# A change to a kernel

A Trainium2 kernel in raw Bass. Each change is traced through the code before it is run; then its result is given, and at the end why.

## The inputs

From the reference program:

~~~python
kernel_name = 'mk_gnn_preln_d4_gnn_r32_810ac8'
~~~

The reference program's inputs, by name, type and shape:

~~~text
x: float32 [3125, 64]
src: int32 [103125]
dst: int32 [103125]
edge_attr_64: float32 [103125, 64]
edge_attr_8: float32 [103125, 8]
edge_weight: float32 [103125]
L0_gnn_W: float32 [64, 64]
L0_gnn_a: float32 [1, 128]
L0_gnn_ln_gamma: float32 [64]
L0_gnn_ln_beta: float32 [64]
L1_gnn_Wk1: float32 [64, 64]
L1_gnn_Wk2: float32 [64, 64]
L1_gnn_Wk3: float32 [64, 576]
L1_gnn_Wv1: float32 [64, 64]
L1_gnn_Wv2: float32 [64, 64]
L1_gnn_Wv3: float32 [64, 576]
L1_gnn_W_logit: float32 [128, 4]
L1_gnn_W_out: float32 [576, 64]
L2_gnn_W: float32 [64, 64]
L2_gnn_a_src: float32 [64]
L2_gnn_a_dst: float32 [64]
L2_gnn_b: float32 [64]
L3_gnn_attn_w: float32 [128]
~~~

## The kernel

This version passes the check below. Parts that the changes do not touch are left out, as marked.

~~~python
from contextlib import ExitStack, contextmanager
import concourse.bass as bass
from concourse import mybir
P = 128
N, D, E = 3125, 64, 103125
NB = -(-N // P)
NP = NB * P
W = 808
K = 4
T = W // K
TW = K * P
S = 8
PAD_SRC, PAD_DST = NP, NP - 1
KG = 8
G, GW = W // KG, KG * P
COLS = 512
NJ = -(-N // COLS)
CROW = 3126
CSIZE = P * NB * CROW
DUMP = NP * N + 1
BEFORE = 2048.0
BIG = 1.0e30
EPS = 1e-5
POOL_COLS = 2560
HEADS = ((0, 10), (10, 28), (28, 46), (46, 64))
ORDER = (0, 2, 1, 3)
HROWS = NP + P
C_ID, C_DUMP, C_SEL, C_NID = 0, P, P + KG, P + KG + 4 * P
C_ALL = C_NID + NB
class Steps:
    def __init__(self, eng, sem):
        self.eng, self.sem, self.n, self.var = eng, sem, 0, None
    def ran(self, ins):
        ins.then_inc(self.sem, 1)
        self.n += 1
    def settle(self):
        if self.var is None:
            if self.n:
                self.eng.wait_ge(self.sem, self.n)
        else:
            self.eng.wait_ge(self.sem, self.var + self.n)
    def do(self, ins):
        self.ran(ins)
        self.settle()
    @contextmanager
    def loop(self, trips, steps):
        n = self.n
        with self.eng.Fori(0, trips) as i:
            self.var = i * steps
            yield i
            assert self.n - n == steps, (self.n - n, steps)
        self.var, self.n = None, n + trips * steps
def build(nc, x_in, src_in, dst_in, dst_before, dst_after, ea64, ea8, ew, w0, a0, gam, bet, wk1, wk2, wk3, wv1, wv2, wv3,
          wlog, wout, w2, a2s, a2d, b2, aw3, const, pair_weights, out):
    F32, BF16, I32 = mybir.dt.float32, mybir.dt.bfloat16, mybir.dt.int32
    ALU, ACT, AX = mybir.AluOpType, mybir.ActivationFunctionType, mybir.AxisListType.X
    c_flat = nc.dram_tensor("c_flat", (CSIZE, 1), F32).ap()
    c_zero_v = c_flat.rearrange("(p b f) o -> p b (f o)", p=P, b=NB)
    c_rows = c_flat[0:NP * N, :].rearrange("(b p f) o -> b p (f o)", b=NB, p=P)
    mask_rows = nc.dram_tensor("mask_rows", (NB, P, N), BF16).ap()
    pair_rows = nc.dram_tensor("pair_rows", (G, GW), F32).ap()
    h_table = nc.dram_tensor("h_table", (HROWS, D), F32).ap()
    xs_dump = nc.dram_tensor("xs_dump", (P, W * D), F32).ap()
    hs_dump = nc.dram_tensor("hs_dump", (T, 3 * D, TW), BF16).ap()
    run_rows = nc.dram_tensor("run_rows", (P * W, D), F32).ap()
    run_v = run_rows.rearrange("(p c) f -> p (c f)", p=P)
    ea64_v = ea64.rearrange("p c f -> p (c f)")
    with ExitStack() as ctx:
        def sb(name, shape, dt=F32):
            return ctx.enter_context(nc.sbuf_tensor(name, shape, dt))
        def sem(name):
            return ctx.enter_context(nc.semaphore(name))
# ... lines 73 to 88 left out
        first_end = sb("first_end", [P, 1], I32)
        end_i = sb("end_i", [P, NB], I32)
        row_i = sb("row_i", [P, NB], I32)
        proj = sb("proj", [P, NB, D + 2])
        main = sb("main", [D, 3, D + 2])
        vrep = sb("vrep", [D, 3, P])
        stat = sb("stat", [P, 4, NB])
        gamb = sb("gamb", [P, D])
        betb = sb("betb", [P, D])
        b2b = sb("b2b", [P, D])
        wtmp = sb("wtmp", [D, 3, D])
        vtmp = sb("vtmp", [D, 2, 2])
        ARENA = 34624
        arena = sb("arena", [P, ARENA])
        firstc = sb("firstc", [P, 2])
        cnt, cnt_in, row_f = (sb(n, [P, NB])[:, :] for n in ("cnt", "cnt_in", "row_f"))
        class Carve:
            def __init__(self):
                self.at = 0
            def __call__(self, cols, dt=F32):
                words = cols if dt in (F32, I32) else -(-cols // 2)
                assert self.at + words <= ARENA, (self.at, words)
                v = arena[:, self.at:self.at + words]
                self.at += words
                return v if dt == F32 else v.bitcast(dt)
        cv = Carve()
        brow = cv(NP)
        ctile = [cv(N) for _ in range(2)]
        stile = [cv(N) for _ in range(2)]
        ptile = [cv(N) for _ in range(2)]
        mask = [cv(N, BF16)[:, 0:N] for _ in range(2)]
        spare = cv(N)
# ... lines 121 to 140 left out
        ht = big_m[0:D, :]
        ctile4 = [*ctile, m_row[:, 0:N], spare]
        unused = big_m.bitcast(BF16)[:, 0:N]
        stile4 = [*stile, spare, m_row[:, 0:N]]
        mask4 = [*mask, *(v.bitcast(BF16)[:, 0:N] for v in ptile)]
        ot = arena[0:D + 1, NP + 2 * N:NP + 2 * N + NP]
        mx = [sb(f"mx{i}", [P, 4]) for i in range(4)]
        slope_score = sb("slope_score", [P, NB])
# ... lines 149 to 165 left out
        def stage():
            c = Carve()
            c.at = stage_at
            return c
# ... lines 170 to 216 left out
        ps = [ctx.enter_context(nc.psum_tensor(f"ps{i}", [P, COLS], F32)) for i in range(8)]
        phase = sem("phase")
        pe_go, pool_go, dve_go = sem("pe_go"), sem("pool_go"), sem("dve_go")
        dve_steps = sem("dve_steps")
        loaded, wloaded, consts = sem("loaded"), sem("wloaded"), sem("consts")
        setup_d, setup_p, setup_a = sem("setup_d"), sem("setup_p"), sem("setup_a")
        c_zeroed, pairs_out = sem("c_zeroed"), sem("pairs_out")
        fb_in = [sem(f"fb_in{i}") for i in range(2)]
        group_ready, scattered = sem("group_ready"), sem("scattered")
        row_found = [sem(f"row_found{i}") for i in range(4)]
        row_counted = sem("row_counted")
        rows_ready = sem("rows_ready")
        ln_var, ln_std, h_ready = sem("ln_var"), sem("ln_std"), sem("h_ready")
        ht_ps, ht_sb = sem("ht_ps"), sem("ht_sb")
        proj_ps, proj_sb, brow_ps, brow_sb = sem("proj_ps"), sem("proj_sb"), sem("brow_ps"), sem("brow_sb")
        c_in = [sem(f"c_in{i}") for i in range(2)]
        c4_in = [sem(f"c4_in{i}") for i in range(4)]
        mask_in = [sem(f"mask_in{i}") for i in range(4)]
        mask_out = [sem(f"mask_out{i}") for i in range(2)]
        row_maxed, bias_ready, scored = sem("row_maxed"), sem("bias_ready"), sem("scored")
        sp_go = sem("sp_go")
        masked, maxed = sem("masked"), sem("maxed")
        arg_ready, clamped, exp_ready, p_ready, pv_done = (
            sem("arg_ready"), sem("clamped"), sem("exp_ready"), sem("p_ready"), sem("pv_done"))
        mt_ps, mt_sb, diag_sb, mrow_ps, mrow_sb = (
            sem("mt_ps"), sem("mt_sb"), sem("diag_sb"), sem("mrow_ps"), sem("mrow_sb"))
        ot_sb, agg_ps = sem("ot_sb"), sem("agg_ps")
        act_q, act_a = sem("act_q"), sem("act_a")
        table_out = sem("table_out")
        ea_in = [sem(f"ea_in{i}") for i in range(2)]
        gathered = [sem(f"gathered{i}") for i in range(2)]
        xs_out = [sem(f"xs_out{i}") for i in range(2)]
        hs_out = [sem(f"hs_out{i}") for i in range(2)]
        tr_ps, eat_sb, u_ready, ut_ps, ut_sb = (
            sem("tr_ps"), sem("eat_sb"), sem("u_ready"), sem("ut_ps"), sem("ut_sb"))
        idx_ready = sem("idx_ready")
        sh_ready, hs_ready = sem("sh_ready"), sem("hs_ready")
        h1_ps, h1_sb, h2k_ps, h2v_ps, h2k_sb, h2v_sb = (
            sem("h1_ps"), sem("h1_sb"), sem("h2k_ps"), sem("h2v_ps"), sem("h2k_sb"), sem("h2v_sb"))
# ... lines 256 to 271 left out
        def barrier(eng, k):
            eng.drain().then_inc(phase, 1)
            eng.wait_ge(phase, 5 * k)
        def at(sem_, value, eng):
            if not (isinstance(value, int) and value <= 0):
                eng.wait_ge(sem_, value)
        def fence(eng, go):
            eng.sem_inc(go, 1)
        block = ctx.enter_context(nc.Block())
        def by_four(loop, first, last, body):
            n = (last - first) // 4
            with loop(n) as i:
                for j in range(first, first + 4):
                    body(i * 4 + j, j % 4, i + j // 4, i * 2 + j // 2)
            for b in range(first + 4 * n, last):
                body(b, b % 4, b // 4, b // 2)
        @block.sync
        def _(sp):
# ... lines 290 to 315 left out
            sp.wait_ge(pairs_out, 16)
            def load_group(g, par, turn):
                if turn is not None:
                    sp.wait_ge(group_ready, turn)
                sp.dma_start(fb[par], pair_rows[bass.ds(g, 1), :].to_broadcast([P, GW])).then_inc(fb_in[par], 16)
            load_group(0, 0, None)
            load_group(1, 1, None)
# ... lines 323 to 326 left out
            barrier(sp, 1)
            def load_pass(rows, tiles, arrived, used, base):
                n = len(tiles)
                def one(b, r, quarter=None, half=None):
                    if not (isinstance(b, int) and b < n):
                        sp.wait_ge(used, b + (base + 1 - n))
                        if not isinstance(b, int):
                            fence(sp, sp_go)
                    sp.dma_start(tiles[r % n], rows[bass.ds(b, 1), :, :].rearrange("o p f -> (o p) f")).then_inc(arrived[r % n], 16)
                for b in range(n):
                    one(b, b)
                by_four(lambda m: sp.Fori(0, m), n, NB, one)
            def load4(b, r):
                sp.dma_start(ctile4[r % 4], c_rows[bass.ds(b, 1), :, :].rearrange("o p f -> (o p) f")).then_inc(c4_in[r % 4], 16)
            def store_mask(b, r):
                sp.wait_ge(masked, b + 1)
                if not isinstance(b, int):
                    fence(sp, sp_go)
                sp.dma_start(mask_rows[bass.ds(b, 1), :, :].rearrange("o p f -> (o p) f"), mask[r % 2]).then_inc(mask_out[r % 2], 16)
            def turn4(b, r, quarter, half):
                store_mask(b, r)
                sp.wait_ge(p_ready, b - 1)
                if not isinstance(b, int):
                    fence(sp, sp_go)
                load4(b + 2, r + 2)
# ... lines 352 to 379 left out
            for s_ in range(S):
                half = s_ % 2
                sp.dma_start(wo[s_ // 2][half * D:(half + 1) * D, :], wout_v[s_]).then_inc(wloaded, 16)
            def p1_load(t, par):
                sp.dma_start(ea[par], ea64_v[:, bass.ds(t * (K * D), K * D)]).then_inc(ea_in[par], 16)
            def p1_stores(t, par, xs_n, h2_n):
                if xs_n is not None:
                    sp.wait_ge(gathered[par], xs_n)
                    sp.dma_start(xs_dump[:, bass.ds(t * (K * D), K * D)], xs[par]).then_inc(xs_out[par], 16)
                if h2_n is not None:
                    sp.wait_ge(hs_ready, t)
                    sp.dma_start(hs_dump[bass.ds(t - 1, 1), :, :].rearrange("o (k d) n -> (o d) k n", k=3), hs[1 - par][0:D, :, :]).then_inc(hs_out[1 - par], 16)
            full = 2 * K * 16
            p1_load(0, 0)
# ... lines 394 to 416 left out
            def p2_rows(t, par):
                sp.dma_start(xs2[par], xs_dump[:, bass.ds(t * (K * D), K * D)]).then_inc(tile_in[par], 16)
            def p2_hidden(t, par):
                for k in range(2):
                    sp.dma_start(hv[par][k], hs_dump[bass.ds(t, 1), k * D:k * D + P, :].rearrange("o p f -> (o p) f")).then_inc(hidden_in[par], 16)
            def p2_store(t, par):
                sp.wait_ge(run_sb, t + 1)
                sp.dma_start(run_v[:, bass.ds(t * (K * D), K * D)], run[par]).then_inc(run_out[par], 16)
            def p2_turn(t, par, store=True, rows=True):
                sp.wait_ge(y_ps, t * 5 - 5)
                p2_hidden(t, par)
                if store:
                    p2_store(t - 3, 1 - par)
                if rows:
                    sp.wait_ge(xa_sb, t)
                    p2_rows(t + 1, 1 - par)
# ... lines 433 to 450 left out
            for k, layer in enumerate((2, 3)):
                load_pass(mask_rows, mask4, mask_in, maxed, NB * k)
                load_pass(c_rows, ctile, c_in, p_ready, NB * (1 + k))
                barrier(sp, 9 + k)
            sp.wait_ge(x_ready, 1)
# ... lines 456 to 459 left out
        def _(pool):
            pool.wait_ge(rows_ready, 1)
            for b in range(NB):
                if b >= 4:
                    pool.wait_ge(row_counted, b - 3)
                pool.indirect_dma_start(out=found[b % 4], out_offset=None, in_=dst_in,
                                        in_offset=bass.IndirectOffsetOnAxis(ap=row_i[:, b:b + 1], axis=0)).then_inc(row_found[b % 4], 16)
            pool.wait_ge(c_zeroed, 16 * NB)
            def scatter(g, par):
                pool.wait_ge(group_ready, g + 1)
                if not isinstance(g, int):
                    fence(pool, pool_go)
                for k in range(KG):
                    pool.indirect_dma_start(out=c_flat, out_offset=bass.IndirectOffsetOnAxis(ap=cidx[par][:, k:k + 1], axis=0),
                                            in_=count[par][:, k:k + 1], in_offset=None,
                                            compute_op=ALU.add, oob_is_err=True).then_inc(scattered, 16)
                pool.wait_ge(scattered, (g + 1) * (16 * KG))
            with pool.Fori(0, (G - 1) // 2) as i:
                scatter(i * 2, 0)
                scatter(i * 2 + 1, 1)
            scatter(G - 1, 0)
            barrier(pool, 1)
            def clamp(tiles, base, cols):
                def body(b, r, quarter, half):
                    pool.wait_ge(arg_ready, b + (base + 1))
                    if not isinstance(b, int):
                        fence(pool, pool_go)
                    tile = tiles[r % len(tiles)][:, 0:cols]
                    pool.tensor_scalar(tile, tile, 0.0, None, ALU.min).then_inc(clamped, 1)
                by_four(lambda n: pool.Fori(0, n), 0, NB, body)
            clamp(stile, 0, N)
            barrier(pool, 2)
            barrier(pool, 3)
            for v in (w1[0], w1[1], w2kk, w2v, k3[4], wo[4], wo[5], sht[0], sht[1]):
                z = pool.memset(v, 0.0)
            z.then_inc(setup_p, 1)
            def p1_gather(t, par, n):
                if n is not None:
                    pool.wait_ge(xs_out[par], n * 16)
                    pool.wait_ge(u_ready, t - 1)
                pool.wait_ge(idx_ready, t + 1)
                if not isinstance(t, int):
                    fence(pool, pool_go)
                for k in range(2 * K):
                    to = (xs, xd)[k // K][par]
                    pool.indirect_dma_start(out=to[:, (k % K) * D:(k % K + 1) * D], out_offset=None, in_=h_table,
                                            in_offset=bass.IndirectOffsetOnAxis(ap=gidx[par][:, k:k + 1], axis=0)).then_inc(gathered[par], 16)
            p1_gather(0, 0, None)
            p1_gather(1, 1, None)
            with pool.Fori(0, (T - 2) // 2) as i:
                for r in range(2):
                    p1_gather(i * 2 + (2 + r), r, i + 1)
# ... lines 512 to 517 left out
            def p2_xa(t, par, n):
                pool.wait_ge(tile_in[par], n)
                if not (isinstance(t, int) and t < 2):
                    pool.wait_ge(xa_ps, t - 1)
                    fence(pool, pool_go)
                pool.tensor_copy(out=shcur[par][:, :, :], in_=split[:, bass.ds(t * K, K), :])
                ac = logit[:, bass.ds(t * K, K), :]
                o = xa[par].rearrange("p (c o f) -> p c o f", c=K, o=2)
                i0 = xs2[par].rearrange("p (c o f) -> p c o f", c=K, o=1)
                for hd, (lo, hi) in enumerate(HEADS):
                    for half in range(2):
                        pool.tensor_tensor(o[:, :, half, lo:hi], i0[:, :, 0, lo:hi], ac[:, :, hd:hd + 1].to_broadcast([P, K, hi - lo]), ALU.mult)
                pool.tensor_tensor(x0[par].rearrange("p (c f) -> p c f", c=K), i0[:, :, 0, :], ac[:, :, 0:1].to_broadcast([P, K, D]), ALU.mult).then_inc(xa_sb, 1)
            p2_xa(0, 0, 16)
            p2_xa(1, 1, 16)
            with pool.Fori(0, (T - 2) // 2) as i:
                for r in range(2):
                    p2_xa(i * 2 + (2 + r), r, i * 16 + 32)
            barrier(pool, 7)
            pool.wait_ge(chain_d, 14)
            pool.indirect_dma_start(out=run_rows, out_offset=bass.IndirectOffsetOnAxis(ap=first_end[:, 0:1], axis=0),
                                    in_=carryc[:, :], in_offset=None, compute_op=ALU.add, oob_is_err=True).then_inc(carry_out, 16)
            pool.wait_ge(carry_out, 16)
            for b in range(NB):
                pool.indirect_dma_start(out=got[:, b, :], out_offset=None, in_=run_rows,
                                        in_offset=bass.IndirectOffsetOnAxis(ap=end_i[:, b:b + 1], axis=0)).then_inc(sums_in, 16)
            barrier(pool, 8)
            for k in range(2):
                clamp(stile4, NB * (1 + k), POOL_COLS)
                barrier(pool, 9 + k)
        @block.tensor
        def _(pe):
            pe.wait_ge(consts, 32)
            pe.wait_ge(setup_d, 4)
            pe.matmul(ps[0][:, 0:P], ones[:, :], diag0, start=True, stop=True).then_inc(setup_a, 1)
            pe.wait_ge(wloaded, 16 * 11)
            for k in range(2):
                last = pe.transpose(ps[1 + k][0:D, 0:D], wtmp[:, k, :], ident[0:D, 0:D])
            last.then_inc(setup_a, 1)
            pe.wait_ge(setup_d, 5)
            pe.matmul(ps[3][0:D, 0:2], wtmp[:, 0, :], vtmp[:, 0, :], start=True, stop=True)
            pe.matmul(ps[4][0:D, 0:2], wtmp[:, 2, :], vtmp[:, 1, :], start=True, stop=True).then_inc(setup_a, 1)
            pe.wait_ge(setup_d, 6)
            def node_stage(k, layer):
# ... lines 562 to 572 left out
                for j in range(NJ):
                    if j == 4:
                        pe.wait_ge(proj_sb, 4 * (k + 1))
                    n = min(COLS, NP - j * COLS)
                    pe.matmul(ps[(4 + j) % 8][:, 0:n], vrep[:, k, :], ht[:, j * COLS:j * COLS + n], start=True, stop=True).then_inc(brow_ps, 1)
            def sums(base, rows):
                def body(b, par, i):
                    pe.wait_ge(p_ready, b + (base + 1))
                    if not isinstance(b, int):
                        fence(pe, pe_go)
                    for j in range(NJ):
                        n = min(COLS, N - j * COLS)
                        last = pe.matmul(ps[j][0:rows, 0:n], lw[par][:, 0:rows], ptile[par][:, j * COLS:j * COLS + n],
                                         start=isinstance(b, int) and b == 0, stop=isinstance(b, int) and b == NB - 1)
                    last.then_inc(pv_done, 1)
                body(0, 0, 0)
                with pe.Fori(0, (NB - 3) // 2) as i:
# ... lines 590 to 593 left out
            def back(k, rows):
                pe.wait_ge(ot_sb, NJ * (k + 1))
                pe.wait_ge(ot_clear, k + 1)
                for b in range(NB):
                    last = pe.transpose(ps[b // 7][:, (b % 7) * rows:(b % 7 + 1) * rows], ot[0:rows, b * P:(b + 1) * P], ident[0:rows, 0:rows])
                    if b % 7 == 6 or b == NB - 1:
                        last.then_inc(agg_ps, 1)
# ... lines 601 to 607 left out
            def p1(t, par, front, heavy, late, n):
                q = 1 - par
                wait = lambda s_, v: at(s_, v, pe)
                def guard():
                    if not isinstance(t, int):
                        fence(pe, pe_go)
                def tb(j):
                    wait(bt_sb, (t - 1) * 4 + j - 1)
                    if j == 0:
                        wait(ut_sb, t * 2)
                    guard()
                    pe.matmul(ps[5 + j % 2][:, :], sel[:, j, :], sht[q], start=True, stop=True).then_inc(tb_ps, 1)
                def kmm(j):
                    wait(bt_sb, (t - 1) * 4 + j + 1)
                    guard()
                    last = pe.matmul(ps[7][D:P, :], k3[j], bt[j], start=j == 0, stop=j == 3)
                    if j == 3:
                        last.then_inc(yk_ps, 1)
# ... lines 626 to 628 left out
                if late:
                    wait(prod_sb, t - 1)
                    wait(lg_sb, t - 2)
                    wait(eat_sb, min(t, T) if isinstance(t, int) else t)
                    guard()
                    for c in range(K):
# ... lines 635 to 695 left out
            barrier(pe, 4)
            def flip(n, out_rows, src, cols):
                pe.wait_ge(chain_d, n)
                pe.transpose(out_rows, src, ident[0:cols, 0:cols]).then_inc(chain_p, 1)
            flip(1, ps[0][0:4, 0:P], repl[:, 0:4], P)
            flip(2, ps[1][0:4, 0:P], repl[:, 4:8], P)
# ... lines 702 to 707 left out
            def p2(t, par, front, heavy, late, n=None):
                q = 1 - par
                wait = lambda s_, v: at(s_, v, pe)
                def guard():
                    if not isinstance(t, int):
                        fence(pe, pe_go)
                def tb(j):
                    wait(dt_sb, (t - 1) * 4 + j - 1)
                    guard()
                    pe.matmul(ps[3 + j % 2][:, :], sel[:, j, :], sht2[q], start=True, stop=True).then_inc(tv_ps, 1)
                def y(j):
                    wait(vt_sb, (t - 1) * 5 + j - 1)
                    guard()
                    bank = ps[5 + (j + q) % 2]
                    for k in range(3):
                        if j < 4:
                            last = pe.matmul(bank[:, :], v3[j][k], hv[q][k // 2], start=k == 0, stop=k == 2)
                        else:
                            for half in range(2):
                                last = pe.matmul(bank[half * D:(half + 1) * D, 0:TW // 2], v3[j][k][:, 0:D],
                                                 hv[q][k // 2][:, half * (TW // 2):(half + 1) * (TW // 2)], start=k == 0, stop=k == 2)
                    last.then_inc(y_ps, 1)
                def om(j):
                    if j < 4:
                        half = j % 2 * D
                        return pe.matmul(ps[7][half:half + D, :], wo[j], vt[j], start=j < 2, stop=False)
                    for k in range(2):
                        last = pe.matmul(ps[7][k * D:(k + 1) * D, k * (TW // 2):(k + 1) * (TW // 2)], wo[4 + k], vt[4], start=False, stop=True)
                    return last
# ... lines 737 to 796 left out
            for k, layer in enumerate((2, 3)):
# ... lines 798 to 804 left out
                for j in range(NJ):
                    n = min(COLS, NP - j * COLS)
                    pe.wait_ge(diag_sb, NJ * k + j + 1)
                    pe.matmul(ps[j][:, 0:n], ones[:, :], m_row[:, j * COLS:j * COLS + n], start=True, stop=True).then_inc(mrow_ps, 1)
# ... lines 809 to 813 left out
        def _(act):
            def deviation(n):
                act.wait_ge(ln_var, n)
                act.activation(stat[:, 3, :], stat[:, 2, :], ACT.Sqrt, bias=eps[:, :], scale=1.0 / D).then_inc(ln_std, 1)
            def node_stage(k):
                for j in range(NJ):
                    n = min(COLS, NP - j * COLS)
                    act.wait_ge(ht_ps, NJ * k + j + 1)
                    act.activation(ht[:, j * COLS:j * COLS + n], ps[j][0:D, 0:n], ACT.Copy).then_inc(ht_sb, 1)
                for j in range(NJ):
                    n = min(COLS, NP - j * COLS)
                    act.wait_ge(brow_ps, NJ * k + j + 1)
                    act.activation(brow[:, j * COLS:j * COLS + n], ps[(4 + j) % 8][:, 0:n], ACT.Copy).then_inc(brow_sb, 1)
            def evac(k, rows):
                act.wait_ge(pv_done, NB * (k + 1))
                for j in range(NJ):
                    n = min(COLS, N - j * COLS)
                    act.activation(ot[0:rows, j * COLS:j * COLS + n], ps[j][0:rows, 0:n], ACT.Copy).then_inc(ot_sb, 1)
            deviation(1)
            node_stage(0)
            barrier(act, 1)
            def l0_mask(b, r, quarter, half):
                act.wait_ge(c4_in[r], quarter * 16 + 16)
                if not (isinstance(b, int) and b < 2):
                    act.wait_ge(row_maxed, b - 1)
                    act.wait_ge(mask_out[r % 2], half * 16)
                act.activation(mask[r % 2], ctile4[r], ACT.Relu, bias=big[:, :], scale=-BIG).then_inc(masked, 1)
            def l0_score(b, r):
                act.wait_ge(bias_ready, b + 1)
                at(exp_ready, b - 1, act)
                act.activation(stile[r % 2], brow[:, 0:N], ACT.Identity, bias=mx[r][:, 0:1], scale=0.2).then_inc(scored, 1)
            def l0_exp(b, r):
                act.wait_ge(clamped, b + 1)
                at(pv_done, b - 1, act)
                act.activation(ptile[r % 2], stile[r % 2], ACT.Exp).then_inc(exp_ready, 1)
            def l0_turn(b, r, quarter, half):
                l0_exp(b, r)
                l0_score(b + 2, (r + 2) % 4)
                l0_mask(b + 3, (r + 3) % 4, quarter + (r + 3) // 4, half + (r % 2 + 3) // 2)
            l0_mask(0, 0, 0, 0)
            l0_mask(1, 1, 0, 0)
            l0_score(0, 0)
            l0_mask(2, 2, 0, 1)
            l0_score(1, 1)
            l0_turn(0, 0, 0, 0)
            l0_turn(1, 1, 0, 0)
            by_four(lambda n: act.Fori(0, n), 2, NB - 3, l0_turn)
            l0_exp(NB - 3, (NB - 3) % 4)
            l0_score(NB - 1, (NB - 1) % 4)
# ... lines 863 to 870 left out
            def keep_logits(t):
                at(lg_ps, t - 1, act)
                act.activation(logit[:, bass.ds((t - 2) * K, K), :], ps[0][:, 256:256 + 4 * K].rearrange("p (c h) -> p c h", h=4), ACT.Copy).then_inc(lg_sb, 1)
            def components(t, par):
                at(ut_ps, t - 1, act)
                act.activation(shcur[par][:, :, :], split[:, bass.ds(t * K, K), :], ACT.Copy).then_inc(sh_ready, 1)
            def p1(t, par, late=True, ahead=True):
                wait = lambda s_, v: at(s_, v, act)
                wait(tr_ps, t + 1)
                wait(h1_ps, t - 1)
# ... lines 881 to 917 left out
            def p2(t, par, front, late):
                wait = lambda s_, v: at(s_, v, act)
                if late:
                    wait(msg_ps, t - 1)
# ... lines 922 to 934 left out
            p2(3, 1, True, True)
            with act.Fori(0, (T - 4) // 2) as i:
                for r in range(2):
                    p2(i * 2 + (4 + r), r, True, True)
            p2(T, 0, False, True)
            p2(T + 1, 1, False, True)
            barrier(act, 7)
            barrier(act, 8)
            for k, layer in enumerate((2, 3)):
                deviation(4 + k)
                node_stage(1 + k)
                for j in range(NJ):
                    n = min(COLS, NP - j * COLS)
                    act.wait_ge(mrow_ps, NJ * k + j + 1)
                    act.activation(big_m[:, j * COLS:j * COLS + n], ps[j][:, 0:n], ACT.Copy).then_inc(mrow_sb, 1)
                def score(b, r):
                    act.activation(stile4[r], big_m[:, 0:N], ACT.Identity,
                                   bias=proj[:, bass.ds(b, 1), D:D + 1].rearrange("p b f -> p (b f)")).then_inc(scored, 1)
                def exp(b, r):
                    act.wait_ge(clamped, b + (NB * (1 + k) + 1))
                    at(pv_done, b + (NB * (1 + k) - 1), act)
                    act.activation(ptile[r % 2], stile4[r], ACT.Exp).then_inc(exp_ready, 1)
                def turn(b, r, quarter, half):
                    exp(b, r)
                    act.wait_ge(exp_ready, b + (NB * (1 + k) + 1))
                    score(b + 4, r)
                act.wait_ge(mrow_ready, k + 1)
                for b in range(4):
                    score(b, b)
                by_four(lambda n: act.Fori(0, n), 0, NB - 4, turn)
                for b in range(NB - 4, NB):
                    exp(b, b % 4)
                evac(1 + k, D + 1)
                if layer == 3:
                    act.wait_ge(act_q, 3)
# ... lines 970 to 972 left out
        def _(dve):
            st = Steps(dve, dve_steps)
            do, ran, settle = st.do, st.ran, st.settle
            V = nc.vector
            def signal(s_):
                dve.drain().then_inc(s_, 1)
# ... lines 979 to 1029 left out
            def bc(v):
                return v.rearrange("p (b o) -> p b o", o=1).to_broadcast([P, NB, D])
            def norm(src, dest, n, relu=0):
                do(V.tensor_reduce(out=stat[:, 0, :], in_=src, op=ALU.add, axis=AX))
                do(V.tensor_scalar(stat[:, 1, :], stat[:, 0, :], 1.0 / D, None, ALU.mult))
                do(V.tensor_tensor(dest, src, bc(stat[:, 1, :]), ALU.subtract))
                do(V.tensor_tensor(tmp_n[:, :, :], dest, dest, ALU.mult))
                V.tensor_reduce(out=stat[:, 2, :], in_=tmp_n[:, :, :], op=ALU.add, axis=AX).then_inc(ln_var, 1)
                dve.wait_ge(ln_std, n)
                do(V.reciprocal(out=stat[:, 0, :], in_=stat[:, 3, :]))
                do(V.tensor_tensor(dest, dest, bc(stat[:, 0, :]), ALU.mult))
                if relu:
                    V.tensor_scalar(dest, dest, 0.0, None, ALU.max).then_inc(h_ready, 1)
                    dve.wait_ge(h_ready, relu)
            def node_stage(k, layer):
                norm(x[:, :, :], h[:, :, :], (1, 3, 4, 5)[layer], layer + 1)
                for g in range(4):
                    n = min(7, NB - 7 * g)
                    dve.wait_ge(proj_ps, 4 * k + g + 1)
                    V.tensor_copy(out=proj[:, 7 * g:7 * g + n, :], in_=ps[g][:, 0:n * (D + 2)].rearrange("p (b f) -> p b f", b=n)).then_inc(proj_sb, 1)
                dve.wait_ge(proj_sb, 4 * (k + 1))
                dve.wait_ge(brow_sb, NJ * (k + 1))
            node_stage(0, 0)
            for b in range(NB):
                dve.wait_ge(row_found[b % 4], 16 * (b // 4 + 1))
                ran(V.scalar_tensor_tensor(junk_w, found[b % 4], nid[:, b:b + 1], ones_w, ALU.is_le, ALU.mult, accum_out=cnt_in[:, b:b + 1]))
                settle()
                V.scalar_tensor_tensor(junk_w, found[b % 4], nid[:, b:b + 1], ones_w, ALU.is_equal, ALU.mult, accum_out=exist[:, b:b + 1]).then_inc(row_counted, 1)
                dve.wait_ge(row_counted, b + 1)
            ran(V.tensor_scalar(exist[:, :], exist[:, :], 1.0, None, ALU.min))
            do(V.scalar_tensor_tensor(cnt, row_f, float(W), cnt_in, ALU.mult, ALU.add))
            do(V.tensor_scalar(cnt, cnt, -1.0, 0.0, ALU.add, ALU.max))
            do(V.tensor_copy(out=end_i[:, :], in_=cnt))
            def group(g, par, n):
                dve.wait_ge(fb_in[par], n * 16)
                if not (isinstance(g, int) and g < 2):
                    dve.wait_ge(scattered, (g - 1) * (16 * KG))
                p4 = pairs[:, bass.ds(g * KG, KG)]
                for k in range(KG):
                    ran(V.scalar_tensor_tensor(products[k], fb[par], pairs[:, bass.ds(g * KG + k, 1)], wj[:, k, :],
                                               ALU.is_equal, ALU.mult, accum_out=count[par][:, k:k + 1]))
                ran(V.tensor_tensor(delta, dump, p4, ALU.subtract))
                settle()
                do(V.scalar_tensor_tensor(later, count[par], BEFORE, delta, ALU.is_ge, ALU.mult))
                V.tensor_tensor(cidx[par], later, p4, ALU.add).then_inc(group_ready, 1)
# ... lines 1075 to 1078 left out
            dve.wait_ge(group_ready, 2)
            with st.loop((G - 3) // 2, 2 * (KG + 2)) as i:
                for r in range(2):
                    group(i * 2 + (2 + r), r, i + 2)
                    dve.wait_ge(group_ready, i * 2 + (3 + r))
            group(G - 1, 0, G // 2 + 1)
            barrier(dve, 1)
            def l0_top(b, r, between=None):
                sc = proj[:, bass.ds(b, 1), D:D + 1].rearrange("p b f -> p (b f)")
                dve.wait_ge(masked, b + 1)
                if not isinstance(b, int):
                    fence(dve, dve_go)
                m = mx[r]
                V.tensor_tensor_reduce(out=unused, in0=brow[:, 0:N], in1=mask[r % 2], scale=1.0, scalar=-3.0e38,
                                       op0=ALU.subtract, op1=ALU.max, accum_out=m[:, 0:1]).then_inc(row_maxed, 1)
                if between:
                    between()
                dve.wait_ge(row_maxed, b + 1)
                do(V.tensor_scalar(m[:, 1:2], m[:, 0:1], sc, None, ALU.add))
                do(V.scalar_tensor_tensor(m[:, 2:3], m[:, 1:2], 0.2, m[:, 1:2], ALU.mult, ALU.max))
                ran(V.tensor_scalar(m[:, 1:2], m[:, 2:3], -1.0, sc, ALU.mult, ALU.add))
                V.scalar_tensor_tensor(m[:, 0:1], sc, 0.2, m[:, 2:3], ALU.mult, ALU.subtract).then_inc(bias_ready, 1)
            def l0_mid(b, r):
                dve.wait_ge(scored, b + 1)
                V.scalar_tensor_tensor(stile[r % 2], brow[:, 0:N], mx[r][:, 1:2], stile[r % 2], ALU.add, ALU.max).then_inc(arg_ready, 1)
            def l0_back(b, r):
                at(pv_done, b - 1, dve)
                dve.wait_ge(exp_ready, b + 1)
                m, par = mx[r], r % 2
                ran(V.scalar_tensor_tensor(ptile[par], ptile[par], 1.0, ctile4[r], ALU.mult, ALU.mult, accum_out=m[:, 3:4]))
                settle()
                do(V.tensor_scalar(m[:, 2:3], m[:, 3:4], 0.0, m[:, 3:4], ALU.is_equal, ALU.add))
                do(V.reciprocal(out=m[:, 2:3], in_=m[:, 2:3]))
                V.tensor_scalar(lw[par][:, 0:D], proj[:, bass.ds(b, 1), 0:D].rearrange("p b f -> p (b f)"), m[:, 2:3], None, ALU.mult).then_inc(p_ready, 1)
            def l0_turn(b, r, quarter, half):
                l0_top(b + 2, (r + 2) % 4, lambda: l0_mid(b + 1, (r + 1) % 4))
                l0_back(b, r)
            l0_top(0, 0)
            l0_top(1, 1)
            l0_mid(0, 0)
            l0_turn(0, 0, 0, 0)
            l0_turn(1, 1, 0, 0)
            by_four(lambda n: st.loop(n, 4 * 6), 2, NB - 2, l0_turn)
            l0_mid(NB - 1, (NB - 1) % 4)
            l0_back(NB - 2, (NB - 2) % 4)
            l0_back(NB - 1, (NB - 1) % 4)
            def collect(k, rows):
                for g in range(4):
                    n = min(7, NB - 7 * g)
                    dve.wait_ge(agg_ps, 4 * k + g + 1)
                    ran(V.tensor_copy(out=agg[:, 7 * g:7 * g + n, 0:rows], in_=ps[g][:, 0:n * rows].rearrange("p (b f) -> p b f", b=n)))
                settle()
            def row_bc(v):
                return v.rearrange("p (o f) -> p o f", o=1).to_broadcast([P, NB, D])
            def clear_tail(k):
                dve.wait_ge(pv_done, NB * (k + 1))
                V.memset(ot[:, N:NP], 0.0).then_inc(ot_clear, 1)
            clear_tail(0)
# ... lines 1137 to 1145 left out
            def split_components(n, squared):
                dve.wait_ge(split_in, n)
                if squared:
                    do(V.tensor_tensor(sh, sh, sh, ALU.mult))
                v, r = (a.rearrange("p (c s) -> p c s", s=S) for a in (sh, rest))
                do(V.tensor_copy(out=split[:, :, 0:S], in_=v))
                do(V.tensor_tensor(r, v, split[:, :, 0:S], ALU.subtract))
                do(V.tensor_copy(out=split[:, :, S:2 * S], in_=r))
                do(V.tensor_tensor(split[:, :, 2 * S:3 * S], r, split[:, :, S:2 * S], ALU.subtract))
# ... lines 1155 to 1176 left out
            def both(t, par, n):
                dve.wait_ge(gathered[par], n)
                at(ut_ps, t - 1, dve)
                a, b_ = (v[par].rearrange("p (c o f) -> p c o f", c=K, o=1).to_broadcast([P, K, 2, D]) for v in (xs, xd))
                V.tensor_tensor(u[par].rearrange("p (c o f) -> p c o f", c=K, o=2), a, b_, ALU.mult).then_inc(u_ready, 1)
            def indices(t, par):
                V.tensor_copy(out=gidx[par][:, :], in_=gidx_all[:, bass.ds(t, 1), :].rearrange("p t k -> p (t k)")).then_inc(idx_ready, 1)
            def p1(t, par, n=None, m=None):
                q = 1 - par
                wait = lambda s_, v: at(s_, v, dve)
                def times(j):
                    wait(tb_ps, (t - 1) * 4 + j + 1)
                    wait(h2k_sb, t)
                    wait(yk_ps, t - 1)
                    V.tensor_tensor(bt[j], ps[5 + j % 2][:, :], h2k[q], ALU.mult).then_inc(bt_sb, 1)
# ... lines 1192 to 1228 left out
            def flipped():
                exchange[0] += 1
                signal(chain_d)
                dve.wait_ge(chain_p, exchange[0])
# ... lines 1233 to 1269 left out
            def per_edge(v):
                return v.rearrange("p (c o) -> p c o", o=1).to_broadcast([P, W, 4])
# ... lines 1272 to 1279 left out
            do(V.tensor_tensor(logit, logit, seg, ALU.mult))
            V.tensor_scalar(logit, logit, 0.0, None, ALU.max).then_inc(act_q, 1)
            barrier(dve, 5)
            split_components(48, False)
            barrier(dve, 6)
            do(V.memset(run[1], 0.0))
            def p2(t, par, heavy, late, n):
                q = 1 - par
                wait = lambda s_, v: at(s_, v, dve)
                def rows(j):
                    wait(tv_ps, (t - 1) * 4 + j + 1)
                    wait(xat_sb, t * 2)
                    wait(vt_sb, (t - 1) * 5 + j - 1)
                    V.tensor_tensor(dt_[j % 2], ps[3 + j % 2][:, :], xat[q], ALU.mult).then_inc(dt_sb, 1)
                def values(j):
                    wait(y_ps, (t - 1) * 5 + j + 1)
                    wait(dt_sb, (t - 1) * 4 + min(j, 3) + 1)
                    wait(half_ps if j < 2 else msg_ps, t - 1)
                    if j < 4:
                        V.tensor_tensor(vt[j], ps[5 + (j + q) % 2][:, :], dt_[j % 2], ALU.mult).then_inc(vt_sb, 1)
                    else:
                        V.tensor_tensor(vt[4], ps[5 + q][:, 0:TW // 2], x0t[q], ALU.mult).then_inc(vt_sb, 1)
# ... lines 1302 to 1352 left out
            for k, layer in enumerate((2, 3)):
# ... lines 1354 to 1357 left out
                def score(b):
                    return proj[:, bass.ds(b, 1), D:D + 1].rearrange("p b f -> p (b f)")
                def largest(b, r, quarter, half):
                    dve.wait_ge(mask_in[r], quarter * 16 + (16 + (7 if r == 0 else 6) * 16 * k))
                    at(maxed, b + NB * k, dve)
                    V.scalar_tensor_tensor(big_m[:, 0:N], mask4[r], score(b), big_m[:, 0:N], ALU.subtract, ALU.max,
                                           reverse0=True).then_inc(maxed, 1)
                largest(0, 0, 0, 0)
                by_four(lambda n: dve.Fori(0, n), 1, NB, largest)
                for j in range(NJ):
                    n = min(4, NB - 4 * j)
                    dve.wait_ge(mt_ps, NJ * k + j + 1)
                    V.tensor_reduce(out=mxt[:, 4 * j:4 * j + n], in_=ps[j][:, 0:n * P].rearrange("p (b n) -> p b n", b=n),
                                    op=ALU.max, axis=AX).then_inc(mt_sb, 1)
                for j in range(NJ):
                    n = min(4, NB - 4 * j)
                    dve.wait_ge(mt_sb, NJ * k + j + 1)
                    V.tensor_tensor(m_row[:, 4 * j * P:(4 * j + n) * P].rearrange("p (b n) -> p b n", b=n),
                                    ident.rearrange("p (o n) -> p o n", o=1).to_broadcast([P, n, P]),
                                    mxt[:, 4 * j:4 * j + n].rearrange("p (b o) -> p b o", o=1).to_broadcast([P, n, P]), ALU.mult).then_inc(diag_sb, 1)
                dve.wait_ge(mrow_sb, NJ * (k + 1))
                do(V.tensor_scalar(slope_score[:, :], proj[:, :, D], slope, None, ALU.mult))
                do(V.tensor_tensor(m_row, big_m, brow, ALU.add))
                do(V.scalar_tensor_tensor(m_row, m_row, slope, m_row, ALU.mult, ALU.max))
                do(V.tensor_tensor(big_m, brow, m_row, ALU.subtract))
                do(V.scalar_tensor_tensor(brow, brow, slope, m_row, ALU.mult, ALU.subtract))
                signal(mrow_ready)
                def mid(b, r):
                    dve.wait_ge(scored, b + (NB * (1 + k) + 1))
                    do(V.scalar_tensor_tensor(stile4[r], brow[:, 0:N], slope_score[:, bass.ds(b, 1)], stile4[r], ALU.add, ALU.max))
                    tail = stile4[r][:, POOL_COLS:N]
                    V.tensor_scalar(tail, tail, 0.0, None, ALU.min).then_inc(arg_ready, 1)
                def rear(b, r, half):
                    par = r % 2
                    dve.wait_ge(exp_ready, b + (1 + NB * (1 + k)))
                    dve.wait_ge(c_in[par], half * 16 + (1 + (13 - par) * k) * 16)
                    at(pv_done, b + (NB * (1 + k) - 1), dve)
                    ran(V.tensor_tensor(ptile[par], ptile[par], ctile[par], ALU.mult))
                    V.tensor_scalar(lw[par][:, 0:D], proj[:, bass.ds(b, 1), 0:D].rearrange("p b f -> p (b f)"), 1.0, None, ALU.mult).then_inc(p_ready, 1)
                def turn(b, r, quarter, half):
                    mid(b + 2, (r + 2) % 4)
                    rear(b, r, half)
                mid(0, 0)
                mid(1, 1)
                by_four(lambda n: st.loop(n, 8), 0, NB - 2, turn)
                for b in range(NB - 2, NB):
                    rear(b, b % 4, b // 2)
                clear_tail(1 + k)
                collect(1 + k, D + 1)
                do(V.tensor_scalar(stat[:, 0, :], agg[:, :, D], 1e-9, None, ALU.max))
                do(V.reciprocal(out=stat[:, 1, :], in_=stat[:, 0, :]))
                do(V.tensor_tensor(agg[:, :, 0:D], agg[:, :, 0:D], bc(stat[:, 1, :]), ALU.mult))
                if layer == 2:
                    do(V.tensor_tensor(agg[:, :, 0:D], agg[:, :, 0:D], row_bc(b2b[:, :]), ALU.add))
                    do(V.tensor_scalar(h[:, :, :], agg[:, :, 0:D], 0.3, None, ALU.mult))
                    do(V.tensor_tensor(h[:, :, :], h[:, :, :], agg[:, :, 0:D], ALU.max))
                else:
                    V.tensor_scalar(h[:, :, :], agg[:, :, 0:D], 0.0, None, ALU.min).then_inc(act_q, 1)
                    dve.wait_ge(act_a, 3)
                    do(V.tensor_scalar(tmp_n[:, :, :], tmp_n[:, :, :], -1.0, None, ALU.add))
                    do(V.tensor_scalar(h[:, :, :], agg[:, :, 0:D], 0.0, None, ALU.max))
                    do(V.tensor_tensor(h[:, :, :], h[:, :, :], tmp_n[:, :, :], ALU.add))
                do(V.tensor_tensor(x[:, :, :], x[:, :, :], h[:, :, :], ALU.add))
# ... lines 1421 to 1423 left out
_INPUTS = ("x", "src", "dst", "dst_before", "dst_after", "edge_attr_64", "edge_attr_8", "edge_weight",
# ... lines 1425 to 1428 left out
def kernel(**inputs):
# ... lines 1430 to 1433 left out
    def rows(a, fill, shape):
        a = np.asarray(a)
        full = np.full((P * W,) + a.shape[1:], fill, a.dtype)
        full[:E] = a
        return full.reshape(shape)
# ... lines 1439 to 1461 left out
    for name in _INPUTS:
        a = np.ascontiguousarray(arrays[name])
        feed[f"in_{name}"] = a
        args.append(nc.dram_tensor(f"in_{name}", a.shape, mybir.dt.from_np(a.dtype), kind="ExternalInput").ap())
    out = nc.dram_tensor("out", (N, D), mybir.dt.float32, kind="ExternalOutput").ap()
# ... lines 1467 to 1469 left out
~~~

## The check

Each version is built for the chip and then run in the instruction-level simulator with its race detector on. The run must end, and the outputs must be finite and agree with the reference within bounds. A version can fail by a data race, a semaphore race, a deadlock, NaN or inf, wrong values, a read of memory that it has not written, or a refusal by the build. The simulator fills memory that was never written with NaN and refuses most reads of bytes that still belong to an earlier tile. The race detector takes semaphore waits and drains, with what follows from them, as order. Queue order serves between TensorE's matmuls and transposes, except in the row-tile case below; on another engine it does not order a compute instruction's write after an earlier compute instruction's read, whatever the distance. It also counts as data races, when nothing orders them, two engines on one PSUM bank and 32-partition quadrant, reads included; two matmuls from different row tiles of one tiling mode into one bank and quadrant; and two Pool instructions in which different Q7 cores both read or both write the same 16 partitions, the cores being counted from each operand's start partition. A wait on an engine's compute instruction covers its earlier compute instructions. Most reads of SBUF or PSUM bytes last written under another tensor's name are refused, padding included.

## Change 1, to the kernel above

~~~diff
--- before.py
+++ after.py
@@ -21,7 +21,6 @@
 BEFORE = 2048.0
 BIG = 1.0e30
 EPS = 1e-5
-POOL_COLS = 2560
 HEADS = ((0, 10), (10, 28), (28, 46), (46, 64))
 ORDER = (0, 2, 1, 3)
 HROWS = NP + P
@@ -236,8 +235,8 @@
         row_maxed, bias_ready, scored = sem("row_maxed"), sem("bias_ready"), sem("scored")
         sp_go = sem("sp_go")
         masked, maxed = sem("masked"), sem("maxed")
-        arg_ready, clamped, exp_ready, p_ready, pv_done = (
-            sem("arg_ready"), sem("clamped"), sem("exp_ready"), sem("p_ready"), sem("pv_done"))
+        arg_ready, exp_ready, p_ready, pv_done = (
+            sem("arg_ready"), sem("exp_ready"), sem("p_ready"), sem("pv_done"))
         mt_ps, mt_sb, diag_sb, mrow_ps, mrow_sb = (
             sem("mt_ps"), sem("mt_sb"), sem("diag_sb"), sem("mrow_ps"), sem("mrow_sb"))
         ot_sb, agg_ps = sem("ot_sb"), sem("agg_ps")
@@ -479,15 +478,6 @@
                 scatter(i * 2 + 1, 1)
             scatter(G - 1, 0)
             barrier(pool, 1)
-            def clamp(tiles, base, cols):
-                def body(b, r, quarter, half):
-                    pool.wait_ge(arg_ready, b + (base + 1))
-                    if not isinstance(b, int):
-                        fence(pool, pool_go)
-                    tile = tiles[r % len(tiles)][:, 0:cols]
-                    pool.tensor_scalar(tile, tile, 0.0, None, ALU.min).then_inc(clamped, 1)
-                by_four(lambda n: pool.Fori(0, n), 0, NB, body)
-            clamp(stile, 0, N)
             barrier(pool, 2)
             barrier(pool, 3)
             for v in (w1[0], w1[1], w2kk, w2v, k3[4], wo[4], wo[5], sht[0], sht[1]):
@@ -543,7 +533,6 @@
                                         in_offset=bass.IndirectOffsetOnAxis(ap=end_i[:, b:b + 1], axis=0)).then_inc(sums_in, 16)
             barrier(pool, 8)
             for k in range(2):
-                clamp(stile4, NB * (1 + k), POOL_COLS)
                 barrier(pool, 9 + k)
         @block.tensor
         def _(pe):
@@ -843,7 +832,7 @@
                 at(exp_ready, b - 1, act)
                 act.activation(stile[r % 2], brow[:, 0:N], ACT.Identity, bias=mx[r][:, 0:1], scale=0.2).then_inc(scored, 1)
             def l0_exp(b, r):
-                act.wait_ge(clamped, b + 1)
+                act.wait_ge(arg_ready, b + 1)
                 at(pv_done, b - 1, act)
                 act.activation(ptile[r % 2], stile[r % 2], ACT.Exp).then_inc(exp_ready, 1)
             def l0_turn(b, r, quarter, half):
@@ -951,7 +940,7 @@
                     act.activation(stile4[r], big_m[:, 0:N], ACT.Identity,
                                    bias=proj[:, bass.ds(b, 1), D:D + 1].rearrange("p b f -> p (b f)")).then_inc(scored, 1)
                 def exp(b, r):
-                    act.wait_ge(clamped, b + (NB * (1 + k) + 1))
+                    act.wait_ge(arg_ready, b + (NB * (1 + k) + 1))
                     at(pv_done, b + (NB * (1 + k) - 1), act)
                     act.activation(ptile[r % 2], stile4[r], ACT.Exp).then_inc(exp_ready, 1)
                 def turn(b, r, quarter, half):
@@ -1105,7 +1094,7 @@
                 at(pv_done, b - 1, dve)
                 dve.wait_ge(exp_ready, b + 1)
                 m, par = mx[r], r % 2
-                ran(V.scalar_tensor_tensor(ptile[par], ptile[par], 1.0, ctile4[r], ALU.mult, ALU.mult, accum_out=m[:, 3:4]))
+                ran(V.scalar_tensor_tensor(ptile[par], ptile[par], 1.0, ctile4[r], ALU.min, ALU.mult, accum_out=m[:, 3:4]))
                 settle()
                 do(V.tensor_scalar(m[:, 2:3], m[:, 3:4], 0.0, m[:, 3:4], ALU.is_equal, ALU.add))
                 do(V.reciprocal(out=m[:, 2:3], in_=m[:, 2:3]))
@@ -1384,22 +1373,20 @@
                 signal(mrow_ready)
                 def mid(b, r):
                     dve.wait_ge(scored, b + (NB * (1 + k) + 1))
-                    do(V.scalar_tensor_tensor(stile4[r], brow[:, 0:N], slope_score[:, bass.ds(b, 1)], stile4[r], ALU.add, ALU.max))
-                    tail = stile4[r][:, POOL_COLS:N]
-                    V.tensor_scalar(tail, tail, 0.0, None, ALU.min).then_inc(arg_ready, 1)
+                    V.scalar_tensor_tensor(stile4[r], brow[:, 0:N], slope_score[:, bass.ds(b, 1)], stile4[r], ALU.add, ALU.max).then_inc(arg_ready, 1)
                 def rear(b, r, half):
                     par = r % 2
                     dve.wait_ge(exp_ready, b + (1 + NB * (1 + k)))
                     dve.wait_ge(c_in[par], half * 16 + (1 + (13 - par) * k) * 16)
                     at(pv_done, b + (NB * (1 + k) - 1), dve)
-                    ran(V.tensor_tensor(ptile[par], ptile[par], ctile[par], ALU.mult))
+                    ran(V.scalar_tensor_tensor(ptile[par], ptile[par], 1.0, ctile[par], ALU.min, ALU.mult))
                     V.tensor_scalar(lw[par][:, 0:D], proj[:, bass.ds(b, 1), 0:D].rearrange("p b f -> p (b f)"), 1.0, None, ALU.mult).then_inc(p_ready, 1)
                 def turn(b, r, quarter, half):
                     mid(b + 2, (r + 2) % 4)
                     rear(b, r, half)
                 mid(0, 0)
                 mid(1, 1)
-                by_four(lambda n: st.loop(n, 8), 0, NB - 2, turn)
+                by_four(lambda n: st.loop(n, 4), 0, NB - 2, turn)
                 for b in range(NB - 2, NB):
                     rear(b, b % 4, b // 2)
                 clear_tail(1 + k)
~~~

### Trace

1. The diff in order.
- `POOL_COLS` goes.
- The semaphore `clamped` goes.
- Pool loses `clamp` on `stile` for layer 0 and on `stile4` for layers 2 and 3; its barriers stay.
- ACT's `l0_exp` and `exp` wait on `arg_ready` instead of `clamped`, with the same numbers.
- DVE's `l0_back` multiplies `ptile` by `ctile4` with `ALU.min, ALU.mult` in place of `ALU.mult, ALU.mult`.
- `mid` drops its `do` and the tail minimum; its one instruction raises `arg_ready`.
- `rear` uses `scalar_tensor_tensor` with min against 1.0, then times `ctile[par]`.
- `st.loop(n, 8)` becomes `st.loop(n, 4)`.

2. Names. The printed uses of `clamped` were Pool's increment and ACT's two waits, and all three are handled. `POOL_COLS` was used in Pool's call and in `mid`; both are gone. Lines left out of `kernel` and `segments` cannot be checked for either name.

3. Counts of `arg_ready`. Layer 0 calls `l0_mid` for b = 0, then b+1 for turns b = 0..22, then 24: 25 increments. ACT's last layer-0 wait is 25. For k = 0, `mid(0)` makes 26 and `exp(0)` waits `0 + 25*1 + 1 = 26`. The turns run b = 0..22 and make `mid(2)`..`mid(24)`, which ends at 50, and `exp(24)` waits 50. For k = 1 the range is 51..75. One engine raises it and nothing clears it, so no other increment can meet a wait.

4. Could the shorter chain deadlock? Layer 0, b = 0: ACT scores 0 and 1, then waits `arg_ready >= 1`. DVE's `l0_mid(0)` needs `scored >= 1`, already made. In turn 0 DVE does `l0_top(2)`, with `l0_mid(1)` needing `scored >= 2`, made by `l0_score(1, 1)`; then `l0_back(0)` needs `exp_ready >= 1`. `l0_top(2)` needs `masked >= 3`, and `l0_mask(2, ...)` comes before `l0_score(1, 1)`. In layers 2 and 3 ACT issues four scores up front, `mid(0)` and `mid(1)` run, and `exp(0)` follows. A middle turn b = 10 has `mid(12)` needing `score(12)`, which comes after `exp(8)`; `exp(8)` needs `mid(8)` and PE's sums of tile 6, both behind it. Pool now reaches `barrier(pool, 2)` early, adds one to `phase` and sits at 10. It cannot add again before the rest arrive, so `phase` keeps its meaning.

5. Step accounting. `rear` has one `ran`; `mid` has none. Four bodies make 4, matching `st.loop(n, 4)`. `by_four` over 0..23 gives 5 trips (b = 0..19), static 20, 21, 22, then two rears: 20 + 3 + 2 = 25 steps per layer. `self.n` is set to `n + trips*steps`, so `collect`'s later `settle` waits for the true total. The assertion holds.

6. Does the lost settle in `mid` open a race? It used to retire the previous `rear`'s `ran`. The write of `ptile[par]` is read by PE after `p_ready`, raised by the following `lw` instruction, and a wait on an engine's compute instruction covers its earlier compute instructions. SP reloads `ctile` on `p_ready`, so the new read of `ctile[par]` is covered too. The next overwrite of `lw[par]` waits `pv_done`, which follows PE's wait on `p_ready`.

7. `stile4`. Mid writes tile b after `scored`; ACT reads it after `arg_ready`; `score(b+4, r)` waits `exp_ready >= b + NB*(1+k) + 1`. For b = 0 that is 26, the exp of tile 0 itself. In layer 0, `l0_score(b)` waits `exp_ready >= b-1`, i.e. exp b-2 done on the same parity. DVE's access to that buffer lies before exp b-2 through `arg_ready`. The buffers that alias `m_row` and `spare` have no Pool accessor left. `clear_tail` and `evac` touch `ot`, over `stile`, only after all `pv_done`.

8. Operands. The new `rear` instruction takes two fp32 SBUF tensors on 128 partitions from partition 0, and an immediate 1.0, the form `l0_back` already takes. The output equals `in0` element for element. Nothing lies in PSUM. This is legal.

9. Is the arithmetic the same? For finite exp(s), min(exp(s), 1) equals exp(min(s, 0)). The question is what s may be now that nothing bounds it before Exp. Take layer 0 for a row with no edge: `mask` is Relu(-1e30*0 + `big`), where the tile `big` is filled in an unprinted line, likely with `BIG`, 1e30. `l0_top` then gives m0 = brow - 1e30, about -1e30. m1 = m0 + sc = -1e30; m2 = max(-2e29, -1e30) = -2e29. Then m1 = -m2 + sc = 2e29 and m0 = 0.2*sc - m2 = 2e29.

10. `l0_score` writes 0.2*brow + 2e29, `l0_mid` takes max(brow + 2e29, that), so the whole row is 2e29. Before the change Pool brought it to 0 and Exp gave 1. Now ACT evaluates Exp(2e29), far beyond 88, which is above fp32 range: `ptile` receives +inf.

11. Do such rows exist? N = 3125 and NP = 3200, so tile b = 24 has 75 padding rows, nodes 3125..3199. Padding pairs fall outside: 3200*3125 + 3199 = 10003199 is above NP*N = 10000000, if the key is that product (its line is not printed). In any case padding pairs could fill one row at most. `l0_back` also tests the sum against 0.0 by `ALU.is_equal`, which shows rows of zero sum are expected. The inf in layer 0 is thus met by b = 24 at the latest, on every schedule.

12. Where does the inf go? `l0_back` computes min(inf, 1.0) = 1, times c = 0 gives 0, so `accum_out` is 0, m2 becomes 1 and the reciprocal is finite. PE sees only finite operands. The final output would be finite and right. The inf lives between ACT's write and DVE's read. Layers 2 and 3 do the same for any column without an edge: `m_row` near -2e29 (near -1e28 in layer 3) makes `big_m` near 2e29 (near 1e28 in layer 3).

13. Is a transient inf allowed? The Trainium skill says Exp of +Inf is +Inf, and that beyond the high threshold a saturation cubic is used; it gives no finite cap. The check counts NaN or inf among its failures, not only a wrong output. The passing code keeps every intermediate finite (1e30, -3.0e38, never inf), and its clamp before Exp was the line that did so here.

14. Weighing. Semaphores, step counts, races and operands close. The only open fault is the inf in `ptile`, certain to arise, and harmless only if intermediate values are not tested for finiteness. If it is tolerated, the riskiest access is the un-settled `ptile` write in `rear`, closed by the following `.then_inc(p_ready, 1)`. The forecast is that the run stops on a non-finite Exp result in layer 0.

Verdict before the run: it produces NaN or inf (chance of passing: 36 in 100).

### Result

The version produced NaN or inf.

~~~text
NonfiniteError: dt.float32@arena_set+9450:[[34624, 128], [1, 3125]]_acted has 234375 nonfinite elements, 58.59375%
~~~

## Trying a fix

Steps 9 to 11 found it. Offset 9450 is NP + 2N, `stile[0]`, read by Exp for tile 24; 234375 is 75 padding rows times 3125. The repair must bound the masked maximum before the shift; layers 2 and 3 carry the same slip at `m_row`.

~~~diff
--- before.py
+++ after.py
@@ -1084,5 +1084,5 @@
                     between()
                 dve.wait_ge(row_maxed, b + 1)
-                do(V.tensor_scalar(m[:, 1:2], m[:, 0:1], sc, None, ALU.add))
+                do(V.tensor_scalar(m[:, 1:2], m[:, 0:1], -100.0, sc, ALU.max, ALU.add))
                 do(V.scalar_tensor_tensor(m[:, 2:3], m[:, 1:2], 0.2, m[:, 1:2], ALU.mult, ALU.max))
                 ran(V.tensor_scalar(m[:, 1:2], m[:, 2:3], -1.0, sc, ALU.mult, ALU.add))
@@ -1367,5 +1367,5 @@
                 dve.wait_ge(mrow_sb, NJ * (k + 1))
                 do(V.tensor_scalar(slope_score[:, :], proj[:, :, D], slope, None, ALU.mult))
-                do(V.tensor_tensor(m_row, big_m, brow, ALU.add))
+                do(V.scalar_tensor_tensor(m_row, big_m, -100.0, brow, ALU.max, ALU.add))
                 do(V.scalar_tensor_tensor(m_row, m_row, slope, m_row, ALU.mult, ALU.max))
                 do(V.tensor_tensor(big_m, brow, m_row, ALU.subtract))
~~~

With the masked maximum held at -100 or above, an empty row or column is shifted by at most about 20 instead of up to 2e29, so Exp stays finite and `ctile` still zeroes it. Ordinary maxima lie far above -100 and keep their values. No instruction, semaphore or step count changes. The remaining risk is a non-edge score more than 88 above its maximum in layers 2 or 3, or an order fault that the stopped run never reached. Chance of passing: 85 in 100.

The patched version passed the check.

The pass confirms that flooring the row maximum in layer 0 cures the fault; it was not run on a chip. Bounding the maximum is one repair, not the only one as "must" in the try says: a minimum with 0.0 before Exp also bounds the argument. In layer 0 the operand that zeroes the row is `ctile4`. The patch gives up no part of the change. The `m_row` hunk was not tested alone. That it mends a like slip rests on the left-out start of `big_m` and on `slope`, and so does "about 20" there. "Ordinary maxima lie far above -100" is a guess about the inputs.

## Why change 1 failed

The deciding rule is the stated check, which counts inf on the way as a failure. Before the change, Pool's minimum with 0.0 turned the argument of Exp into 0. The new `ALU.min` in `l0_back` comes after Exp, too late.

On a chip, likely only the checker objects: min(inf, 1.0) is 1, times a count of 0 is 0. The Trainium skill (ScalarE: Activation LUTs) says Exp overflows far positive and names no fault for it; not run.

The trace in hindsight. The forecast was right, and steps 9 to 11 decided it. The run settles step 13's doubt: a transient inf is refused. Step 10 places the inf in `ptile`, where Exp writes. The message names the same values by the view of `stile[0]`, the operand that Exp reads, with `_acted` added, and so does not contradict the step. Step 9's value for `big` and step 11's pair key rest on left-out lines. Step 12's remark on layers 2 and 3 rests on the unprinted `slope` and on the start value of `big_m`; no run shows such a column. The count also rules those columns out as the source here, since a bad column would give a multiple of 128.

To carry over. When a clamp moves from before Exp to after it, compute the Exp argument for every element that the clamp used to bound, fully masked and padding rows among them, because equal final values do not keep the intermediate finite.
